# A change to a kernel

A Trainium2 kernel in Tile for eight cores. Each change is traced through the code before it is run; then its result is given, and at the end why.

## The inputs

From the reference program:

~~~python
kernel_name = 'mk_macaron_d1_jaxref_r8_ecfd3b'
~~~

The reference program's inputs, by name, type and shape, before any split over the cores:

~~~text
L0_attn_x: bfloat16 [8, 256, 128]
L0_attn_Wq: bfloat16 [512, 128]
L0_attn_Wk: bfloat16 [512, 128]
L0_attn_Wv: bfloat16 [1024, 128]
L0_attn_Wg: bfloat16 [1024, 128]
L0_attn_Wo: bfloat16 [128, 1024]
L0_attn_gn_weight: bfloat16 [1024]
L0_attn_gn_bias: bfloat16 [1024]
L0_ffn_ln1_g: bfloat16 [128]
L0_ffn_ln1_b: bfloat16 [128]
L0_ffn_w_qkv: bfloat16 [128, 384]
L0_ffn_b_qkv: bfloat16 [384]
L0_ffn_w_o: bfloat16 [128, 128]
L0_ffn_b_o: bfloat16 [128]
L0_ffn_ln2_g: bfloat16 [128]
L0_ffn_ln2_b: bfloat16 [128]
L0_ffn_gate_w: bfloat16 [128, 8]
L0_ffn_gate_b: bfloat16 [8]
L0_ffn_W1: bfloat16 [8, 128, 512]
L0_ffn_b1: bfloat16 [8, 512]
L0_ffn_W2: bfloat16 [8, 512, 128]
L0_ffn_b2: bfloat16 [8, 128]
~~~

## The kernel

This version passes the check below.

~~~python
from types import SimpleNamespace
import numpy as np
import ml_dtypes
import concourse.bass as bass
import concourse.tile as tile
from concourse import mybir
F32 = mybir.dt.float32
BF = mybir.dt.bfloat16
I32 = mybir.dt.int32
AF = mybir.ActivationFunctionType
ALU = mybir.AluOpType
AX = mybir.AxisListType
EPS = 1e-5
LIMIT = 60.0
SC = 8.0 ** -0.5
CF = 0.25
KB = 1.0 / (128.0 * CF)
MESH = ("core_a", "core_b", "hbm")
def input_shard_spec():
    return {"L0_attn_x": (MESH, None, None)}
def _tables():
    p = np.arange(128)
    t = np.arange(256, dtype=np.float64)
    inv = 1.0 / 10000.0 ** ((p % 32) * 2 / 64.0)
    ang = t[None, :] * inv[:, None]
    sgn = np.where(p % 64 < 32, -1.0, 1.0)[:, None]
    tab = np.zeros((128, 4, 2, 2, 256))
    for ot in range(4):
        h = ot * 2 + p // 64
        s = np.log2(1.0 - 2.0 ** (-5.0 - h))
        gq = 2.0 ** (t[None, :] * s[:, None]) / 8.0
        gk = 2.0 ** (-t[None, :] * s[:, None])
        tab[:, ot, 0, 0] = np.cos(ang) * gq
        tab[:, ot, 0, 1] = np.sin(ang) * gq * sgn
        tab[:, ot, 1, 0] = np.cos(ang) * gk
        tab[:, ot, 1, 1] = np.sin(ang) * gk * sgn
    return tab.reshape(128, -1).astype(np.float32).astype(ml_dtypes.bfloat16)
def kernel(tc, ins, outs):
    nc = tc.nc
    out = outs[0]
    I = {k.replace("L0_", ""): v for k, v in ins.items()}
    with tc.sbuf_pool(name="w", bufs=1) as W, tc.sbuf_pool(name="act", bufs=1) as P, \
            tc.sbuf_pool(name="rot", bufs=3) as R2, tc.sbuf_pool(name="hid", bufs=5) as RH, \
            tc.psum_pool(name="pa", bufs=2) as PA, tc.psum_pool(name="pb", bufs=4) as PB:
        cnt = [0]
        def pa(dt=F32):
            cnt[0] += 1
            return PA.tile([128, 1024], dt, tag="A", name=f"pa{cnt[0]}")
        def pb(dt=F32, n=512):
            cnt[0] += 1
            return PB.tile([128, n], dt, tag="B", name=f"pb{cnt[0]}")
        def sb(shape, dt, name):
            cnt[0] += 1
            return P.tile(shape, dt, name=f"{name}_{cnt[0]}")
        def wt(shape, dt, name):
            return W.tile(shape, dt, name=name)
        with tc.manual_schedule():
            body(nc, tc, I, W, R2, RH, pa, pb, sb, wt)
            x3 = body.x3
            every = W.tile([128, 8, 2, 128], BF, name="every")
            with tc.collective(replica_groups=[list(range(8))], shared_outs=[every[:]], sems=2) as cc:
                for a in range(2):
                    cc.remote_dma_broadcast_einops(every[:, :, a, :], x3[:, 128 * a:128 * a + 128],
                                                   remote_sem=cc.sems[a], repeat="R p f -> S p R f")
                for a in range(2):
                    cc.wait_inc(cc.sems[a], 16, acquire=[every[:, :, a, :]])
        nc.sync.dma_start(out=out[:, :, :].rearrange("r (p a) d -> p r a d", a=2), in_=every[:])
def body(nc, tc, I, W, R2, RH, pa, pb, sb, wt):
    V, S, G, T = nc.vector, nc.scalar, nc.gpsimd, nc.tensor
    with tc.manual_schedule():
        S.preload_act_table_set("natural_log_exp_and_others")
        tab_d = nc.inline_tensor(_tables(), name="tab_d")
        x0 = wt([128, 2, 128], BF, "x0")
        vb = wt([128, 8], BF, "vb")
        vg = wt([8, 2, 128], BF, "vg")
        wqkv = wt([128, 384], BF, "wqkv")
        w1 = wt([128, 8, 512], BF, "w1")
        w2 = wt([128, 8, 4, 128], BF, "w2")
        b1b = wt([128, 8, 512], BF, "b1b")
        woTf = wt([128, 128], BF, "woTf")
        wo_f = wt([128, 128], BF, "wo_f")
        gw_b = wt([128, 8], BF, "gw_b")
        gb_bc = wt([128, 8], BF, "gb_bc")
        b2r = wt([8, 128], BF, "b2r")
        nv = wt([128, 8, 128], BF, "nv")
        wqT = wt([128, 2, 2, 512], BF, "wqT")
        wgT = wt([128, 1024], BF, "wgT")
        tab = wt([128, 4, 2, 2, 256], BF, "tab")
        woT = wt([128, 8, 128], BF, "woT")
        def ld(dst, src):
            nc.sync.dma_start(out=dst, in_=src)
        def ldv(c0, name, n=1):
            nc.sync.dma_start(out=vb[:, c0:c0 + n], in_=I[name].rearrange("(c p) -> p c", p=128),
                              allow_slow_non_contiguous=True)
        def ldt(dst, name):
            nc.sync.dma_start_transpose(out=dst, in_=I[name][:, :])
        def ldw1(e, n):
            e = slice(e, e + n)
            nc.sync.dma_start(out=w1[:, e], in_=I["ffn_W1"][e].rearrange("e d f -> d e f"))
        def ldw2(e, n):
            e = slice(e, e + n)
            nc.sync.dma_start(out=w2[:, e], in_=I["ffn_W2"][e].rearrange("e (p j) d -> p e j d", j=4))
        def ldb1(e, n):
            nc.sync.dma_start(out=b1b[:, e:e + n, :].rearrange("p e f -> p (e f)"),
                              in_=I["ffn_b1"][e:e + n].rearrange("e f -> (e f)").rearrange("(o n) -> o n", o=1)
                              .to_broadcast([128, 512 * n]))
        def ldgb():
            nc.sync.dma_start(out=gb_bc[:],
                              in_=I["ffn_gate_b"].rearrange("(o d) -> o d", o=1).to_broadcast([128, 8]))
        def ldtab(ot):
            nc.sync.dma_start(out=tab[:, ot].rearrange("p b c t -> p (b c t)"), in_=tab_d[:, 1024 * ot:1024 * ot + 1024])
        ones = wt([128, 128], BF, "ones")
        m16 = wt([128, 16], BF, "m16")
        ident = wt([128, 128], BF, "ident")
        epsc = wt([128, 2], F32, "epsc")
        warm = wt([128, 512], BF, "warm")
        M4 = wt([128, 4, 128], BF, "M4")
        m4 = wt([128, 4], BF, "m4")
        cen = wt([128, 128], BF, "cen")
        identf = wt([128, 128], F32, "identf")
        cmask = wt([128, 128], BF, "cmask")
        sel = wt([128, 8, 128], BF, "sel")
        ebig = wt([128, 8, 128], BF, "ebig")
        v9s = [wt([128, 2, 16, 9], BF, f"v9_{i}") for i in range(2)]
        safes = [wt([128, 2, 128], BF, f"safe{i}") for i in range(2)]
        V.memset(ones[:], 1.0)
        def c_m16():
            G.affine_select(out=m16[:], in_=ones[:, 0:16], pattern=[[-8, 16]], compare_op=ALU.is_ge, fill=0.0, base=0,
                            channel_multiplier=1)
            G.affine_select(out=m16[:], in_=m16[:], pattern=[[8, 16]], compare_op=ALU.is_ge, fill=0.0, base=7,
                            channel_multiplier=-1)
        def c_id():
            G.affine_select(out=ident[:], in_=ones[:], pattern=[[-1, 128]], compare_op=ALU.is_equal, fill=0.0, base=0,
                            channel_multiplier=1)
        def c_eps():
            V.memset(epsc[:, 0:1], EPS)
            V.memset(epsc[:, 1:2], EPS * EPS)
        def c_warm():
            V.memset(warm[:], 0.0)
        def c_M4():
            V.tensor_reduce(out=m4[:], in_=m16[:].rearrange("p (g j) -> p j g", j=4), axis=AX.X, op=ALU.max)
            V.tensor_copy(M4[:], m4[:].unsqueeze(2).to_broadcast([128, 4, 128]))
        def heat(n):
            if n:
                wp = pb()
                T.matmul(wp[:], lhsT=warm[:, 0:128], rhs=warm[:], start=True, stop=True)
        vc = wt([128, 7], F32, "vc")
        def col(i):
            return vc[:, i:i + 1]
        def c_vb():
            V.tensor_copy(vc[:, 0:5], vb[:, 0:5])
        def c_v9(n):
            G.memset(v9s[n][:], 1.0)
        def c_idf():
            G.tensor_copy(identf[:], ident[:])
        def c_cen():
            G.tensor_scalar_add(cen[:], ident[:], -1.0 / 128)
        def c_lc():
            G.tensor_copy(vc[:, 5:7], vb[:, 5:7])
            G.tensor_scalar_mul(bkb[:], vb[:, 6:7], KB)
            G.tensor_scalar(LC[:], cen[:], col(5), bkb[:], ALU.mult, ALU.add)
        def c_cb(i):
            c = (4, 6, 7)[i]
            G.tensor_copy(cb_[:, i, :], vb[:, c:c + 1].to_broadcast([128, 128]))
        def c_safe(n):
            G.memset(safes[n][:], 0.0)
        def c_gwg():
            G.tensor_scalar_mul(gwg[:], gw_b[:], col(5))
        def c_ebig():
            G.memset(ebig[:], 0.0)
            G.memset(ebig[:].rearrange("p h c -> p (h c)")[:, 0:1024:129], 1.0 / 128)
        def c_sel():
            G.affine_select(out=sel[:], in_=ones[:].unsqueeze(1).to_broadcast([128, 8, 128]),
                            pattern=[[-1, 8], [0, 128]], compare_op=ALU.is_equal, fill=0.0, base=0,
                            channel_multiplier=1)
        def c_cmask():
            G.affine_select(out=cmask[:], in_=ones[:], pattern=[[1, 128]], compare_op=ALU.is_ge, fill=0.0, base=0,
                            channel_multiplier=-1)
        def copy(eng, dst, src, bias=None):
            if eng is S:
                S.copy(dst, src) if bias is None else S.activation(dst, src, AF.Identity, bias=bias)
            else:
                eng.tensor_copy(dst, src) if bias is None else eng.tensor_scalar_add(dst, src, bias)
        w1a = wt([128, 8, 512], BF, "w1a")
        LC = wt([128, 128], BF, "LC")
        bkb = wt([128, 1], F32, "bkb")
        gwg = wt([128, 8], F32, "gwg")
        bobs = wt([128, 264], F32, "bobs")
        bobc, bob, gbb = bobs[:, 0:128], bobs[:, 128:256], bobs[:, 256:264]
        woc = wt([128, 128], BF, "woc")
        cb_ = wt([128, 3, 128], BF, "colb")
        pp = {}
        def w1m(e):
            pp["w1", e] = ps = pb()
            T.matmul(ps[:], lhsT=LC[:], rhs=w1[:, e, :], start=True, stop=True)
        def w1e(e):
            V.scalar_tensor_tensor(w1a[:, e, :], b1b[:, e, :], KB, pp["w1", e][:], ALU.mult, ALU.add)
        def wocm():
            pp["woc"] = ps = pb()
            T.matmul(ps[:, 0:128], lhsT=woTf[:], rhs=cen[:], start=True, stop=True)
        def woce(eng):
            copy(eng, woc[:], pp["woc"][:, 0:128])
        def smallm():
            pp["small"] = ps = pb()
            T.matmul(ps[:, 0:128], lhsT=cb_[:, 0, :], rhs=woc[:], start=True, stop=False)
            T.matmul(ps[:, 0:128], lhsT=cb_[:, 2, :], rhs=cen[:], start=False, stop=True)
            T.matmul(ps[:, 128:256], lhsT=cb_[:, 0, :], rhs=wo_f[:], start=True, stop=False)
            T.matmul(ps[:, 128:256], lhsT=cb_[:, 2, :], rhs=ident[:], start=False, stop=True)
            T.matmul(ps[:, 256:264], lhsT=cb_[:, 1, :], rhs=gw_b[:], start=True, stop=False)
            T.matmul(ps[:, 256:264], lhsT=ident[:], rhs=gb_bc[:], start=False, stop=True)
        def smalle(eng):
            copy(eng, bobs[:], pp["small"][:, 0:264])
        wvT = wt([128, 8, 128], BF, "wvT")
        wow = wt([128, 8, 128], BF, "wow")
        wob = wt([128, 8, 128], BF, "wob")
        gnc = wt([128, 2, 8], F32, "gnc")
        def rotw(w, s, eng):
            o = wqT[:, w, 0, :].rearrange("p (b s i) -> p b s i", s=2, i=32)
            r = wqT[:, w, 1, :].rearrange("p (b s i) -> p b s i", s=2, i=32)
            copy(eng, r[:, :, s, :], o[:, :, 1 - s, :])
        def wvm(half):
            pp["wv", half] = ps = pb()
            for h in range(4):
                T.matmul(ps[:, 128 * h:128 * h + 128], lhsT=nv[:, 4 * half + h, :], rhs=cen[:], start=True, stop=True)
        def wve(half, eng):
            copy(eng, wvT[:, 4 * half:4 * half + 4, :].rearrange("p a b -> p (a b)"), pp["wv", half][:])
        def gnm():
            pp["gn"] = ps = pb(BF, 1024)
            for i in range(2):
                T.transpose(ps[:, 8 * i:8 * i + 8], vg[:, i, :], ident[0:8, 0:8])
        def gne(eng):
            copy(eng, gnc[:].rearrange("p a b -> p (a b)"), pp["gn"][:, 0:16])
        def wosc(i, k, eng):
            hs = slice(4 * k, 4 * k + 4)
            dst = (wow, wob)[i]
            eng.tensor_tensor(out=dst[:, hs], in0=woT[:, hs],
                              in1=gnc[:, i, hs].unsqueeze(2).to_broadcast([128, 4, 128]), op=ALU.mult)
        def stats(xt, mv, a):
            st = sb([128, 6], F32, "st")
            V.bn_stats(out=st[:], in_=xt[:, a, :])
            V.bn_aggr(out=mv[:, a, :], in_=st[:])
        def rstd(dst, src, scale=1.0, bias=None):
            l = sb([128, src.shape[-1]], F32, "l")
            S.activation(l[:], src, AF.Ln, bias=epsc[:, 0:1] if bias is None else bias, scale=scale)
            S.activation(dst, l[:], AF.Exp, scale=-0.5)
        shared = {"PT": sb([128, 2, 2, 16, 128], BF, "PT"), "q4": sb([128, 2, 4, 128], BF, "q4")}
        def ffn(xin, n, last):
            q_ = lambda a: slice(128 * a, 128 * a + 128)
            mv = sb([128, 2, 2], F32, "mv")
            r2 = sb([128, 2], F32, "r2")
            r1 = sb([128, 2], F32, "r1")
            h = sb([128, 2, 128], BF, "h")
            hT = sb([128, 256], BF, "hT")
            hp, qp = {}, {}
            qs = sb([128, 256], BF, "qs")
            kT = sb([128, 256], BF, "kT")
            q4 = shared["q4"]
            xp = sb([128, 2, 128], F32, "xp")
            v9 = v9s[n]
            def st(a):
                stats(xin, mv, a)
            def rl2(a):
                rstd(r2[:, a:a + 1], mv[:, a, 1:2], 1.0 + EPS, epsc[:, 1:2])
            def rl1():
                rstd(r1[:], mv[:, :, 1])
            def hn(a):
                V.tensor_scalar(h[:, a, :], xin[:, a, :], mv[:, a, 0:1], r2[:, a:a + 1], ALU.subtract, ALU.mult)
            def ht(a):
                hp[a] = pb(BF, 1024)
                T.transpose(hp[a][:, 0:128], h[:, a, :], ident[:])
            def hte(a, eng):
                if eng is S:
                    S.activation(hT[:, q_(a)], hp[a][:, 0:128], AF.Identity, bias=col(1), scale=col(0))
                else:
                    V.tensor_scalar(hT[:, q_(a)], hp[a][:, 0:128], col(0), col(1), ALU.mult, ALU.add)
            def mask_q(a, eng):
                eng.tensor_tensor(out=q4[:, a], in0=M4[:], in1=qs[:, q_(a)].unsqueeze(1).to_broadcast([128, 4, 128]),
                                  op=ALU.mult)
            def qm(a):
                qp[a] = pb()
                T.matmul(qp[a][:, 0:128], lhsT=wqkv[:, 0:128], rhs=hT[:, q_(a)], start=True, stop=True)
            def km(a):
                if a == 0:
                    qp["k"] = pa()
                T.matmul(qp["k"][:, 512 * a:512 * a + 128], lhsT=wqkv[:, 128:256], rhs=hT[:, q_(a)], start=True,
                         stop=True)
            def vm(a):
                if a == 0:
                    qp["v"] = pa()
                T.matmul(qp["v"][:, 512 * a:512 * a + 128], lhsT=hT[:, q_(a)], rhs=wqkv[:, 256:384], start=True,
                         stop=True)
            def xpv(a, eng):
                eng.tensor_scalar(xp[:, a, :], xin[:, a, :], mv[:, a, 0:1], r1[:, a:a + 1], ALU.subtract, ALU.mult)
            def qe(a, eng):
                copy(eng, qs[:, q_(a)], qp[a][:, 0:128], col(2))
            def ke(a, eng):
                copy(eng, kT[:, q_(a)], qp["k"][:, 512 * a:512 * a + 128])
            def ve(a, eng):
                copy(eng, v9[:, a, :, 0:8], qp["v"][:, 512 * a:512 * a + 128].rearrange("p (h d) -> p h d", d=8))
            PT = shared["PT"]
            on = sb([128, 2, 128], BF, "on")
            safe = safes[n]
            fl = sb([128, 1], I32, "fl")
            xpc = sb([128, 2, 128], F32, "xpc")
            bx = sb([128, 2, 128], F32, "bx")
            sps = {}
            def sc(c):
                a, hg, kt = c // 4, (c // 2) % 2, c % 2
                sps[c] = sp = pa()
                for i in range(2):
                    g = 2 * hg + i
                    ps = slice(32 * g, 32 * g + 32)
                    T.matmul(sp[:, 512 * i:512 * i + 512], lhsT=kT[ps, q_(kt)],
                             rhs=q4[ps, a].rearrange("p h q -> p (h q)"), start=True, stop=True)
            def ex(c):
                a, hg, kt = c // 4, (c // 2) % 2, c % 2
                S.activation(PT[:, kt, a, 8 * hg:8 * hg + 8, :].rearrange("p h q -> p (h q)"), sps[c][:], AF.Exp,
                             scale=SC)
            avs = {}
            def av(a, hg):
                if hg == 0:
                    avs[a] = pb()
                v = avs[a][:, 0:144].rearrange("p (h c) -> p h c", c=9)
                for i in range(8 * hg, 8 * hg + 8):
                    for kt in range(2):
                        T.matmul(v[:, i, :], lhsT=PT[:, kt, a, i, :], rhs=v9[:, kt, i, :], start=(kt == 0),
                                 stop=(kt == 1))
            def avn(a, hg):
                v = avs[a][:, 0:144].rearrange("p (h c) -> p h c", c=9)
                hs = slice(8 * hg, 8 * hg + 8)
                rc = sb([128, 8], F32, "rcf")
                V.reciprocal(rc[:], v[:, hs, 8])
                V.tensor_tensor(out=on[:, a, 64 * hg:64 * hg + 64].rearrange("p (h c) -> p h c", c=8),
                                in0=v[:, hs, 0:8], in1=rc[:].unsqueeze(2).to_broadcast([128, 8, 8]), op=ALU.mult)
            def select(a, hs):
                V.copy_predicated(on[:, a, hs], fl[:, 0:1].to_broadcast([128, hs.stop - hs.start]), safe[:, a, hs])
            bd = {}
            def bound1():
                aq = sb([128, 2], F32, "aq")
                V.tensor_reduce(out=aq[:, 0:1], in_=qs[:], axis=AX.X, op=ALU.max, apply_absolute_value=True)
                V.tensor_reduce(out=aq[:, 1:2], in_=kT[:], axis=AX.X, op=ALU.max, apply_absolute_value=True)
                bd["pr"] = sb([128, 128], BF, "pr")
                V.tensor_scalar(bd["pr"][:], ones[:], aq[:, 0:1], aq[:, 1:2], ALU.mult, ALU.mult)
            def bound2m():
                bd["bp"] = bp = pb()
                T.matmul(bp[:, 0:16], lhsT=bd["pr"][:], rhs=m16[:], start=True, stop=True)
            def bound2e():
                bm = sb([128, 1], F32, "bm")
                V.tensor_reduce(out=bm[:], in_=bd["bp"][:, 0:16], axis=AX.X, op=ALU.max)
                V.tensor_scalar(fl[:], bm[:], LIMIT / SC, None, ALU.is_gt)
            def fallback():
                rv = nc.values_load(fl[0:1, 0:1], min_val=0, max_val=1)
                with tc.If(rv != 0):
                    with tc.For_i(0, 16) as hd:
                        sp = pb()
                        tp = pb(BF, 1024)
                        km = R2.tile([128, 256], BF, name="km")
                        V.tensor_tensor(out=km[:], in0=kT[:], in1=m16[:, bass.ds(hd, 1)].to_broadcast([128, 256]),
                                        op=ALU.mult)
                        for a in range(2):
                            T.matmul(sp[:, 0:256], lhsT=qs[:, q_(a)], rhs=km[:], start=True, stop=True)
                            nm = R2.tile([128, 1], F32, name="nm")
                            V.tensor_reduce(out=nm[:], in_=sp[:, 0:256], axis=AX.X, op=ALU.max, negate=True)
                            V.tensor_scalar_mul(nm[:], nm[:], SC)
                            pe = R2.tile([128, 256], BF, name="pe")
                            S.activation(pe[:], sp[:, 0:256], AF.Exp, bias=nm[:], scale=SC)
                            for kt in range(2):
                                T.transpose(tp[:, q_(kt)], pe[:, q_(kt)], ident[:])
                            pt = R2.tile([128, 256], BF, name="pts")
                            V.tensor_copy(pt[:], tp[:, 0:256])
                            avp = sp[:, 256:265]
                            for kt in range(2):
                                T.matmul(avp, lhsT=pt[:, q_(kt)],
                                         rhs=v9[:, kt, bass.ds(hd, 1), :].rearrange("p h c -> p (h c)"),
                                         start=(kt == 0), stop=(kt == 1))
                            rc = R2.tile([128, 1], F32, name="rc")
                            V.reciprocal(rc[:], sp[:, 264:265])
                            V.tensor_scalar_mul(safe[:, a, bass.ds(hd * 8, 8)], sp[:, 256:264], rc[:])
            oT = sb([128, 256], BF, "oT")
            yT, hf, hb = {}, {}, {}
            ops = {}
            def o_T(a):
                ops[a] = pb(BF, 1024)
                T.transpose(ops[a][:, 0:128], on[:, a, :], ident[:])
            def o_e(a, eng):
                copy(eng, oT[:, q_(a)], ops[a][:, 0:128])
            def xpc_(a, eng):
                eng.tensor_tensor(out=xpc[:, a, :], in0=xp[:, a, :], in1=bobc, op=ALU.add)
            def bx_(eng):
                eng.tensor_tensor(out=bx[:], in0=xp[:], in1=bob.unsqueeze(1).to_broadcast([128, 2, 128]), op=ALU.add)
                eng.tensor_scalar_mul(bx[:], bx[:], 0.5)
                eng.tensor_tensor(out=bx[:], in0=bx[:], in1=xin[:], op=ALU.add)
            def y_0(a):
                yT[a] = pb()
                T.matmul(yT[a][:, 0:128], lhsT=xpc[:, a, :], rhs=identf[:], start=True, stop=False)
            def y_T(a):
                T.matmul(yT[a][:, 0:128], lhsT=woc[:], rhs=oT[:, q_(a)], start=False, stop=True)
            sy, ys = {}, {}
            def sq(a, eng):
                sy[a] = sb([128, 128], BF, "sqy")
                if eng is S:
                    S.activation(sy[a][:], yT[a][:, 0:128], AF.Square)
                else:
                    ys[a] = sb([128, 128], F32, "ys")
                    V.tensor_copy(ys[a][:], yT[a][:, 0:128])
                    V.tensor_tensor(out=sy[a][:], in0=ys[a][:], in1=ys[a][:], op=ALU.mult)
            def sumsq(a):
                T.matmul(yT[a][:, 128:256], lhsT=ones[:], rhs=sy[a][:], start=True, stop=True)
            rb = {}
            def rs(a):
                rb[a] = sb([128, 128], F32, "rb")
                rstd(rb[a][:], yT[a][:, 128:256], 1.0 / 128)
            def hfe(a):
                hf[a] = sb([128, 128], F32, "hf")
                V.tensor_tensor(out=hf[a][:], in0=yT[a][:, 0:128], in1=rb[a][:], op=ALU.mult)
            def hbe(a, eng):
                hb[a] = sb([128, 128], BF, "hb")
                copy(eng, hb[a][:], hf[a][:], CF)
            lp, ew, acc = {}, {}, sb([128, 2, 128], F32, "acc")
            def gate_mm(a):
                lp[a] = pb()
                T.matmul(lp[a][:, 256:264], lhsT=hf[a][:], rhs=gwg[:], start=True, stop=True)
            gt, ge = {}, {}
            def gate1(a):
                gt[a] = sb([128, 16], F32, "lg")
                V.tensor_tensor(out=gt[a][:, 0:8], in0=lp[a][:, 256:264], in1=gbb, op=ALU.add)
                V.max(out=gt[a][:, 8:16], in_=gt[a][:, 0:8])
                ge[a] = sb([128, 10], F32, "eg")
                V.tensor_scalar(ge[a][:], gt[a][:, 0:10], gt[a][:, 8:9], None, ALU.subtract)
            def gexp(a):
                S.activation(ge[a][:], ge[a][:], AF.Exp)
            def gate2(a):
                em = sb([128, 8], F32, "em")
                V.scalar_tensor_tensor(em[:], gt[a][:, 0:8], gt[a][:, 9:10], ge[a][:, 0:8], ALU.is_ge, ALU.mult)
                den = sb([128, 1], F32, "den")
                V.tensor_scalar(den[:], ge[a][:, 9:10], 2.0, 2.0, ALU.mult, ALU.add)
                rd = sb([128, 1], F32, "rd")
                V.reciprocal(rd[:], den[:])
                ew[a] = sb([128, 8], F32, "ew")
                V.tensor_scalar_mul(ew[a][:], em[:], rd[:])
            ewT = {}
            def base1(a):
                T.transpose(lp[a][0:8, 128:256], ew[a][:], identf[:])
            def base1e(a, eng):
                ewT[a] = sb([8, 128], BF, "ewT")
                if eng is S:
                    S.mul(ewT[a][:], lp[a][0:8, 128:256], 2.0)
                else:
                    eng.tensor_scalar_mul(ewT[a][:], lp[a][0:8, 128:256], 2.0)
            def base2(a):
                T.matmul(lp[a][:, 0:128], lhsT=oT[:, q_(a)], rhs=wo_f[:], start=True, stop=False)
                T.matmul(lp[a][:, 0:128], lhsT=ewT[a][:], rhs=b2r[:], start=False, stop=True)
            def base2e(a):
                V.scalar_tensor_tensor(acc[:, a, :], lp[a][:, 0:128], 0.5, bx[:, a, :], ALU.mult, ALU.add)
            up, hid, dn = {}, {}, {}
            def up_(a, u):
                up[a, u] = p = pa()
                for i in range(2):
                    for j in range(4):
                        T.matmul(p[:, 512 * i + 128 * j:512 * i + 128 * j + 128],
                                 lhsT=w1a[:, 2 * u + i, :].rearrange("p (c j) -> p j c", j=4)[:, j, :], rhs=hb[a][:],
                                 start=True, stop=True)
                hid[a, u] = RH.tile([128, 2, 512], BF, name="hid")
            def act(a, u, split):
                hflat = hid[a, u][:].rearrange("p e f -> p (e f)")
                if split:
                    S.activation(hid[a, u][:, 0, :], up[a, u][:, 0:512], AF.Relu)
                    V.tensor_scalar_max(hid[a, u][:, 1, :], up[a, u][:, 512:1024], 0.0)
                else:
                    S.activation(hflat, up[a, u][:], AF.Relu)
            def dn_(a, u):
                dn[a, u] = p = pb()
                for i in range(2):
                    for j in range(4):
                        T.matmul(p[:, q_(i)], lhsT=hid[a, u][:, i, 128 * j:128 * j + 128], rhs=w2[:, 2 * u + i, j, :],
                                 start=(j == 0), stop=(j == 3))
            res = acc if not last else wt([128, 256], BF, "mine")
            def comb(a, e):
                dst = acc[:, a, :]
                if last and e == 7:
                    dst = res[:, q_(a)]
                V.scalar_tensor_tensor(dst, dn[a, e // 2][:, q_(e % 2)], ew[a][:, e:e + 1], acc[:, a, :], ALU.mult,
                                       ALU.add)
            return SimpleNamespace(**locals())
        def retention(x1):
            h = sb([128, 2, 128], BF, "rh")
            hT = sb([128, 256], BF, "rhT")
            mv = sb([128, 2, 2], F32, "rmv")
            rr = sb([128, 2], F32, "rrr")
            qk = sb([128, 4, 2, 256], BF, "qk")
            vt = sb([128, 2, 8, 128], BF, "vt")
            sg = sb([128, 8, 256], BF, "sg")
            ST = sb([128, 8, 3, 128], BF, "ST")
            sqo = sb([128, 8, 256], BF, "sqo")
            og = sb([128, 8, 256], BF, "og")
            u = sb([128, 8, 256], BF, "u")
            x2 = sb([128, 2, 128], F32, "x2")
            hp = {}
            def st(a):
                stats(x1, mv, a)
            def ln(a):
                rstd(rr[:, a:a + 1], mv[:, a, 1:2])
            def hn(a):
                V.tensor_scalar(h[:, a, :], x1[:, a, :], mv[:, a, 0:1], rr[:, a:a + 1], ALU.subtract, ALU.mult)
            def ht(a):
                hp[a] = pb(BF, 1024)
                T.transpose(hp[a][:, 0:128], h[:, a, :], ident[:])
            def hte(a, eng):
                copy(eng, hT[:, a:256:2], hp[a][:, 0:128])
            tmps, rps, sps = {}, {}, {}
            def rotm(ot, w):
                rps[ot, w] = ps = pb()
                for c in range(2):
                    T.matmul(ps[:, 256 * c:256 * c + 256], lhsT=wqT[:, w, c, 128 * ot:128 * ot + 128], rhs=hT[:],
                             start=True, stop=True)
            def rotv(ot, w):
                if ot not in tmps:
                    tmps[ot] = sb([128, 2, 2, 256], BF, "rtmp")
                V.tensor_tensor(out=tmps[ot][:, w], in0=rps[ot, w][:].rearrange("p (c t) -> p c t", c=2),
                                in1=tab[:, ot, w], op=ALU.mult)
            def rota(ot, w, eng):
                eng.tensor_tensor(out=qk[:, ot, w], in0=tmps[ot][:, w, 0, :], in1=tmps[ot][:, w, 1, :], op=ALU.add)
            gps, vps = {}, {}
            def gm(i):
                gps[i] = ps = pb()
                for k in range(2):
                    T.matmul(ps[:, 256 * k:256 * k + 256], lhsT=wgT[:, 256 * i + 128 * k:256 * i + 128 * k + 128],
                             rhs=hT[:], start=True, stop=True)
            def ge(i):
                S.activation(sg[:, 2 * i:2 * i + 2, :].rearrange("p a t -> p (a t)"), gps[i][:], AF.Silu)
            def vm(c, a):
                vps[c, a] = ps = pb()
                T.matmul(ps[:], lhsT=hT[:, 128 * a:128 * a + 128],
                         rhs=wvT[:, 4 * c:4 * c + 4, :].rearrange("p a b -> p (a b)"), start=True, stop=True)
            def ve(c, a, eng):
                copy(eng, vt[:, a, 4 * c:4 * c + 4, :].rearrange("p a b -> p (a b)"), vps[c, a][:])
            def score(ot):
                ps = pa()
                for i in range(2):
                    rs_ = slice(64 * i, 64 * i + 64)
                    T.matmul(ps[:, 512 * i:512 * i + 256], lhsT=qk[rs_, ot, 1, 0:128], rhs=qk[rs_, ot, 0, :],
                             start=True, stop=True)
                for i in range(2):
                    rs_ = slice(64 * i, 64 * i + 64)
                    T.matmul(ps[:, 512 * i + 256:512 * i + 384], lhsT=qk[rs_, ot, 1, 128:256],
                             rhs=qk[rs_, ot, 0, 128:256], start=True, stop=True)
                sps[ot] = ps[:].rearrange("p (h b t) -> p h b t", h=2, b=4)
            def mask(ot, eng):
                dst = ST[:, 2 * ot:2 * ot + 2, 0:3:2, :]
                if eng is V:
                    V.tensor_tensor(out=dst, in0=sps[ot][:, :, 0:3:2, :],
                                    in1=cmask[:].unsqueeze(1).unsqueeze(1).to_broadcast([128, 2, 2, 128]), op=ALU.mult)
                else:
                    S.copy(dst, sps[ot][:, :, 0:3:2, :])
                    for i in range(2):
                        G.affine_select(out=ST[:, 2 * ot + i, 0:3:2, :], in_=ST[:, 2 * ot + i, 0:3:2, :],
                                        pattern=[[0, 2], [1, 128]], compare_op=ALU.is_ge, fill=0.0, base=0,
                                        channel_multiplier=-1)
            def offd(ot, eng):
                copy(eng, ST[:, 2 * ot:2 * ot + 2, 1, :], sps[ot][:, :, 1, :])
            ops = {}
            def outp(ot):
                ps = pb()
                for i in range(2):
                    hd = 2 * ot + i
                    T.matmul(ps[:, 256 * i:256 * i + 256], lhsT=vt[:, 0, hd, :],
                             rhs=ST[:, hd, 0:2, :].rearrange("p a t -> p (a t)"), start=True, stop=True)
                    T.matmul(ps[:, 256 * i + 128:256 * i + 256], lhsT=vt[:, 1, hd, :], rhs=ST[:, hd, 2, :],
                             start=False, stop=True, skip_group_check=True)
                ops[ot] = ps
            def square(ot):
                ps = ops[ot]
                S.activation(sqo[:, 2 * ot:2 * ot + 2, :].rearrange("p a t -> p (a t)"), ps[:], AF.Square)
            def ogm(ot):
                ps = ops[ot]
                V.tensor_tensor(out=og[:, 2 * ot:2 * ot + 2, :].rearrange("p a t -> p (a t)"), in0=ps[:],
                                in1=sg[:, 2 * ot:2 * ot + 2, :].rearrange("p a t -> p (a t)"), op=ALU.mult)
            pvs, r8s, prs = {}, {}, {}
            def var(half, k):
                if k == 0:
                    pvs[half] = pb()
                for hd in (4 * half + 2 * k, 4 * half + 2 * k + 1):
                    T.matmul(pvs[half][:, 0:256], lhsT=ebig[:, hd, :], rhs=sqo[:, hd, :], start=(hd == 4 * half),
                             stop=(hd == 4 * half + 3))
            def rnorm(half):
                lv = sb([128, 256], F32, "lv")
                S.activation(lv[:], pvs[half][:, 0:256], AF.Ln, bias=epsc[:, 0:1])
                r8s[half] = r8 = sb([128, 256], BF, "r8")
                S.activation(r8[:], lv[:], AF.Exp, scale=-0.5)
            def bcast(half):
                prs[half] = pr = pa()
                for k in range(4):
                    T.matmul(pr[:, 256 * k:256 * k + 256], lhsT=sel[:, 4 * half + k, :], rhs=r8s[half][:], start=True,
                             stop=True)
            def unorm(half, k):
                pr = prs[half]
                hs = slice(4 * half + 2 * k, 4 * half + 2 * k + 2)
                V.tensor_tensor(out=u[:, hs, :].rearrange("p a t -> p (a t)"),
                                in0=og[:, hs, :].rearrange("p a t -> p (a t)"),
                                in1=pr[:, 512 * k:512 * k + 512], op=ALU.mult)
            yp = [None, None]
            def proj(a, bias, q):
                fst = yp[a] is None
                if fst:
                    yp[a] = pb()
                srcs, wts = (sg, wob) if bias else (u, wow)
                for hd in (2 * q, 2 * q + 1):
                    T.matmul(yp[a][:, 0:128], lhsT=srcs[:, hd, a:256:2], rhs=wts[:, hd, :], start=fst,
                             stop=not bias and hd == 7)
                    fst = False
            def fin(a):
                V.tensor_add(x2[:, a, :], yp[a][:, 0:128], x1[:, a, :])
            return SimpleNamespace(**locals())
        A = ffn(x0, 0, False)
        R = retention(A.acc)
        B = ffn(R.x2, 1, True)
        body.x3 = B.res
        c_warm()
        heat(1)
        c_id()
        c_idf()
        c_eps()
        ld(x0[:], I["attn_x"][0].rearrange("(p a) d -> p a d", a=2))
        c_cen()
        c_m16()
        A.st(0)
        A.rl2(0)
        c_M4()
        A.hn(0)
        heat(1)
        A.ht(0)
        heat(1)
        heat(1)
        heat(1)
        ldv(0, "ffn_ln1_g")
        ldv(6, "ffn_ln2_b")
        ldv(2, "ffn_b_qkv", 3)
        ld(wqkv[:], I["ffn_w_qkv"][:, :])
        ldv(5, "ffn_ln2_g")
        ldv(7, "ffn_b_o")
        ldv(1, "ffn_ln1_b")
        ldw1(0, 4)
        ld(wo_f[:], I["ffn_w_o"][:, :])
        ldgb()
        ldb1(0, 4)
        ldt(woTf[:], "ffn_w_o")
        ldw1(6, 2)
        ldt(wqT[:, 0, 0, :], "attn_Wq")
        ld(nv[:], I["attn_Wv"].rearrange("(a p) i -> p a i", p=128))
        ld(gw_b[:], I["ffn_gate_w"][:, :])
        ldw2(0, 4)
        ldw1(4, 2)
        ldb1(4, 2)
        ldt(wgT[:], "attn_Wg")
        ld(vg[:, 1, :], I["attn_gn_bias"].rearrange("(a b) -> a b", b=128))
        ldb1(6, 2)
        ldtab(0)
        ldt(woT[:], "attn_Wo")
        ld(vg[:, 0, :], I["attn_gn_weight"].rearrange("(a b) -> a b", b=128))
        ldtab(2)
        ldw2(4, 4)
        ld(b2r[:], I["ffn_b2"][:, :])
        ldtab(3)
        ldt(wqT[:, 1, 0, :], "attn_Wk")
        ldtab(1)
        c_cb(0)
        c_cb(2)
        c_lc()
        c_safe(0)
        c_v9(0)
        A.st(1)
        A.rl2(1)
        A.rl1()
        A.hn(1)
        A.ht(1)
        heat(1)
        c_vb()
        A.hte(0, V)
        A.hte(1, S)
        A.km(0)
        A.qm(0)
        A.qm(1)
        A.vm(0)
        heat(1)
        A.km(1)
        A.vm(1)
        A.xpv(1, V)
        A.qe(1, S)
        A.ke(0, S)
        A.ve(1, S)
        A.ke(1, S)
        A.ve(0, S)
        A.mask_q(1, G)
        c_cb(1)
        A.qe(0, V)
        A.xpv(0, V)
        A.mask_q(0, V)
        A.bound1()
        heat(1)
        A.sc(0)
        A.ex(0)
        A.sc(1)
        heat(1)
        w1m(1)
        A.ex(1)
        heat(1)
        w1m(0)
        A.sc(2)
        wocm()
        woce(V)
        A.ex(2)
        heat(1)
        w1e(0)
        w1e(1)
        A.sc(3)
        A.ex(3)
        A.av(0, 0)
        A.sc(4)
        A.avn(0, 0)
        A.ex(4)
        smallm()
        A.bound2m()
        heat(1)
        smalle(V)
        A.sc(5)
        A.av(0, 1)
        A.sc(6)
        heat(1)
        A.ex(5)
        A.avn(0, 1)
        A.bound2e()
        A.fallback()
        A.select(0, slice(0, 128))
        A.xpc_(0, G)
        A.bx_(G)
        c_gwg()
        A.xpc_(1, G)
        rotw(1, 1, G)
        c_v9(1)
        A.sc(7)
        A.o_T(0)
        A.o_e(0, V)
        heat(1)
        A.y_0(0)
        A.y_T(0)
        A.sq(0, V)
        w1m(3)
        w1m(4)
        A.sumsq(0)
        w1e(3)
        A.ex(6)
        A.ex(7)
        A.rs(0)
        A.hfe(0)
        A.hbe(0, V)
        A.av(1, 0)
        A.avn(1, 0)
        A.select(1, slice(0, 64))
        A.y_0(1)
        w1m(2)
        w1e(4)
        A.up_(0, 0)
        A.av(1, 1)
        heat(1)
        A.avn(1, 1)
        A.select(1, slice(64, 128))
        w1e(2)
        A.o_T(1)
        A.gate_mm(0)
        A.gate1(0)
        A.gexp(0)
        A.act(0, 0, 0)
        w1m(5)
        w1m(7)
        A.o_e(1, V)
        A.y_T(1)
        A.up_(0, 1)
        A.act(0, 1, 0)
        w1e(5)
        A.gate2(0)
        A.sq(1, V)
        w1m(6)
        A.up_(0, 2)
        A.sumsq(1)
        A.base1(0)
        A.rs(1)
        A.base1e(0, S)
        A.act(0, 2, 0)
        A.dn_(0, 1)
        w1e(6)
        w1e(7)
        A.up_(0, 3)
        A.dn_(0, 0)
        A.hfe(1)
        A.base2(0)
        A.base2e(0)
        A.gate_mm(1)
        A.gate1(1)
        A.hbe(1, V)
        A.comb(0, 0)
        A.comb(0, 1)
        A.act(0, 3, 0)
        A.gexp(1)
        A.dn_(0, 3)
        A.up_(1, 0)
        A.act(1, 0, 0)
        A.dn_(0, 2)
        A.comb(0, 2)
        A.gate2(1)
        A.comb(0, 3)
        A.comb(0, 4)
        A.up_(1, 1)
        A.base1(1)
        A.act(1, 1, 0)
        A.base1e(1, V)
        A.comb(0, 5)
        A.dn_(1, 0)
        A.up_(1, 2)
        A.base2(1)
        gnm()
        A.act(1, 2, 0)
        A.up_(1, 3)
        A.dn_(1, 1)
        gne(S)
        A.comb(0, 6)
        A.comb(0, 7)
        A.base2e(1)
        rotw(0, 0, G)
        c_sel()
        wosc(1, 0, G)
        wosc(1, 1, G)
        c_safe(1)
        c_ebig()
        rotw(0, 1, G)
        wosc(0, 0, G)
        c_cmask()
        wosc(0, 1, G)
        A.comb(1, 0)
        A.comb(1, 1)
        A.comb(1, 2)
        A.comb(1, 3)
        R.st(0)
        A.act(1, 3, 0)
        R.ln(0)
        A.dn_(1, 2)
        A.comb(1, 4)
        A.comb(1, 5)
        R.hn(0)
        wvm(1)
        A.dn_(1, 3)
        rotw(1, 0, V)
        A.comb(1, 6)
        A.comb(1, 7)
        R.st(1)
        heat(1)
        heat(1)
        R.ln(1)
        wve(1, V)
        R.hn(1)
        R.ht(0)
        wvm(0)
        heat(1)
        R.hte(0, V)
        heat(1)
        heat(1)
        R.ht(1)
        R.hte(1, S)
        heat(1)
        R.rotm(0, 1)
        R.gm(2)
        wve(0, S)
        S.preload_act_table_set("silu_and_others")
        R.rotm(0, 0)
        R.ge(2)
        R.rotv(0, 1)
        R.rotv(0, 0)
        R.rota(0, 0, G)
        R.rota(0, 1, V)
        R.rotm(1, 1)
        R.gm(0)
        R.ge(0)
        R.rotm(1, 0)
        R.rotm(2, 0)
        R.gm(1)
        R.ge(1)
        R.vm(0, 0)
        R.score(0)
        R.ve(0, 0, S)
        R.rotv(1, 1)
        R.rotv(1, 0)
        R.rota(1, 1, G)
        R.rota(1, 0, G)
        R.gm(3)
        R.vm(0, 1)
        R.ge(3)
        R.ve(0, 1, S)
        R.rotv(2, 0)
        R.mask(0, V)
        R.offd(0, V)
        R.rota(2, 0, V)
        S.preload_act_table_set("natural_log_exp_and_others")
        R.rotm(2, 1)
        R.rotv(2, 1)
        R.rota(2, 1, G)
        R.vm(1, 0)
        R.rotm(3, 1)
        R.score(1)
        R.vm(1, 1)
        R.ve(1, 0, S)
        R.rotv(3, 1)
        R.mask(1, V)
        R.offd(1, S)
        R.rotm(3, 0)
        R.score(2)
        R.offd(2, V)
        R.rotv(3, 0)
        R.rota(3, 0, G)
        R.outp(0)
        R.square(0)
        R.ve(1, 1, S)
        R.outp(1)
        R.mask(2, V)
        R.ogm(0)
        R.rota(3, 1, V)
        R.var(0, 0)
        R.outp(2)
        R.square(1)
        R.var(0, 1)
        R.rnorm(0)
        R.score(3)
        R.mask(3, V)
        R.ogm(1)
        R.proj(0, 1, 0)
        R.proj(0, 1, 1)
        R.bcast(0)
        R.offd(3, S)
        R.square(2)
        R.outp(3)
        R.square(3)
        R.var(1, 0)
        R.var(1, 1)
        R.rnorm(1)
        R.proj(0, 1, 2)
        R.proj(1, 1, 0)
        R.proj(1, 1, 1)
        R.proj(0, 1, 3)
        R.unorm(0, 0)
        R.unorm(0, 1)
        R.bcast(1)
        R.ogm(3)
        R.ogm(2)
        R.proj(0, 0, 0)
        R.proj(0, 0, 1)
        R.unorm(1, 0)
        R.proj(0, 0, 2)
        R.proj(1, 1, 2)
        R.proj(1, 1, 3)
        R.proj(1, 0, 0)
        R.proj(1, 0, 1)
        R.unorm(1, 1)
        R.proj(0, 0, 3)
        R.proj(1, 0, 2)
        R.proj(1, 0, 3)
        R.fin(0)
        R.fin(1)
        heat(1)
        heat(1)
        heat(1)
        B.st(0)
        B.rl2(0)
        B.st(1)
        B.rl2(1)
        B.rl1()
        B.hn(0)
        B.ht(0)
        B.hn(1)
        B.ht(1)
        B.hte(0, V)
        B.xpv(0, G)
        B.hte(1, V)
        heat(1)
        B.qm(0)
        B.km(0)
        heat(1)
        B.qm(1)
        B.km(1)
        heat(1)
        B.vm(0)
        B.vm(1)
        B.ke(1, S)
        B.ke(0, S)
        B.ve(1, S)
        B.ve(0, S)
        B.qe(1, S)
        B.mask_q(1, G)
        B.qe(0, V)
        B.mask_q(0, V)
        B.sc(0)
        B.ex(0)
        B.sc(1)
        B.ex(1)
        B.xpc_(0, V)
        B.bound1()
        heat(1)
        B.sc(2)
        B.ex(2)
        B.bound2m()
        B.sc(3)
        B.av(0, 0)
        B.avn(0, 0)
        B.ex(3)
        B.sc(4)
        B.bound2e()
        B.fallback()
        B.av(0, 1)
        B.avn(0, 1)
        B.select(0, slice(0, 128))
        B.ex(4)
        B.sc(6)
        B.sc(5)
        B.ex(6)
        B.ex(5)
        B.o_T(0)
        B.y_0(0)
        B.o_e(0, V)
        B.y_T(0)
        heat(1)
        B.sq(0, V)
        B.sumsq(0)
        B.rs(0)
        B.av(1, 0)
        B.avn(1, 0)
        B.hfe(0)
        B.hbe(0, V)
        heat(1)
        B.sc(7)
        B.ex(7)
        B.gate_mm(0)
        B.up_(0, 0)
        B.gate1(0)
        B.gexp(0)
        B.act(0, 0, 0)
        B.av(1, 1)
        B.up_(0, 1)
        B.act(0, 1, 0)
        B.xpv(1, V)
        B.xpc_(1, V)
        B.avn(1, 1)
        B.select(1, slice(64, 128))
        B.select(1, slice(0, 64))
        B.bx_(G)
        B.y_0(1)
        B.o_T(1)
        B.o_e(1, V)
        B.up_(0, 2)
        B.y_T(1)
        B.gate2(0)
        B.dn_(0, 0)
        B.act(0, 2, 0)
        B.sq(1, V)
        B.base1(0)
        B.sumsq(1)
        B.base1e(0, V)
        B.rs(1)
        B.hfe(1)
        B.hbe(1, V)
        B.up_(0, 3)
        B.base2(0)
        B.dn_(0, 1)
        B.act(0, 3, 0)
        B.gate_mm(1)
        B.up_(1, 0)
        B.act(1, 0, 0)
        B.base2e(0)
        B.comb(0, 0)
        B.comb(0, 1)
        B.gate1(1)
        B.comb(0, 2)
        B.gexp(1)
        B.gate2(1)
        B.comb(0, 3)
        B.up_(1, 3)
        B.dn_(0, 3)
        B.up_(1, 1)
        B.dn_(0, 2)
        B.act(1, 1, 0)
        B.act(1, 3, 0)
        B.base1(1)
        B.base1e(1, V)
        B.comb(0, 4)
        B.comb(0, 5)
        B.dn_(1, 0)
        B.base2(1)
        B.base2e(1)
        B.comb(0, 6)
        B.comb(1, 0)
        B.up_(1, 2)
        B.act(1, 2, 0)
        B.dn_(1, 1)
        B.dn_(1, 3)
        B.dn_(1, 2)
        B.comb(0, 7)
        heat(1)
        B.comb(1, 1)
        B.comb(1, 2)
        B.comb(1, 3)
        B.comb(1, 4)
        B.comb(1, 5)
        B.comb(1, 6)
        B.comb(1, 7)
        heat(1)
        heat(1)
~~~

## The check

Each version is built for the chip and then run in the instruction-level simulator with its race detector on. The run must end, and the outputs must be finite and agree with the reference within bounds. A version can fail by a data race, a semaphore race, a deadlock, NaN or inf, wrong values, a read of memory that it has not written, or a refusal by the build. The simulator fills memory that was never written with NaN and refuses most reads of bytes that still belong to an earlier tile. Tile gives a tile its slot at its first write; tiles of one tag take their slots in the order in which the code first writes them, while other ready work may be reordered; a deadlock over slots is found when the kernel is built.

## Change 1, to the kernel above

~~~diff
--- before.py
+++ after.py
@@ -10,8 +10,9 @@
 AF = mybir.ActivationFunctionType
 ALU = mybir.AluOpType
 AX = mybir.AxisListType
+ET = mybir.EngineType
 EPS = 1e-5
-LIMIT = 60.0
+LIMIT = -1.0
 SC = 8.0 ** -0.5
 CF = 0.25
 KB = 1.0 / (128.0 * CF)
@@ -349,13 +350,13 @@
                 V.tensor_reduce(out=bm[:], in_=bd["bp"][:, 0:16], axis=AX.X, op=ALU.max)
                 V.tensor_scalar(fl[:], bm[:], LIMIT / SC, None, ALU.is_gt)
             def fallback():
-                rv = nc.values_load(fl[0:1, 0:1], min_val=0, max_val=1)
+                rv = nc.values_load(fl[0:1, 0:1], engines=(ET.Activation, ET.PE, ET.DVE), min_val=0, max_val=1)
                 with tc.If(rv != 0):
-                    with tc.For_i(0, 16) as hd:
+                    for hd in range(16):
                         sp = pb()
                         tp = pb(BF, 1024)
                         km = R2.tile([128, 256], BF, name="km")
-                        V.tensor_tensor(out=km[:], in0=kT[:], in1=m16[:, bass.ds(hd, 1)].to_broadcast([128, 256]),
+                        V.tensor_tensor(out=km[:], in0=kT[:], in1=m16[:, hd:hd + 1].to_broadcast([128, 256]),
                                         op=ALU.mult)
                         for a in range(2):
                             T.matmul(sp[:, 0:256], lhsT=qs[:, q_(a)], rhs=km[:], start=True, stop=True)
@@ -371,11 +372,11 @@
                             avp = sp[:, 256:265]
                             for kt in range(2):
                                 T.matmul(avp, lhsT=pt[:, q_(kt)],
-                                         rhs=v9[:, kt, bass.ds(hd, 1), :].rearrange("p h c -> p (h c)"),
+                                         rhs=v9[:, kt, hd, :],
                                          start=(kt == 0), stop=(kt == 1))
                             rc = R2.tile([128, 1], F32, name="rc")
                             V.reciprocal(rc[:], sp[:, 264:265])
-                            V.tensor_scalar_mul(safe[:, a, bass.ds(hd * 8, 8)], sp[:, 256:264], rc[:])
+                            V.tensor_scalar_mul(safe[:, a, 8 * hd:8 * hd + 8], sp[:, 256:264], rc[:])
             oT = sb([128, 256], BF, "oT")
             yT, hf, hb = {}, {}, {}
             ops = {}
~~~

### Trace

1. The diff, hunk by hunk.
   - Hunk 1 adds `ET = mybir.EngineType` and sets `LIMIT` to -1.0. `LIMIT` is used only in the constant of `bound2e`, which writes `fl`.
   - Hunk 2 gives `values_load` an explicit list of three engines and replaces `tc.For_i(0, 16)` by a Python `range(16)`. The mask column becomes `m16[:, hd:hd + 1]`. Tag B in PSUM and the `R2` tags km, nm, pe, pts and rc are touched.
   - Hunk 3 makes the `v9` operand `v9[:, kt, hd, :]`.
   - Hunk 3 also makes the `safe` slice `8 * hd:8 * hd + 8`.

2. What does the new limit do? `V.tensor_scalar(fl[:], bm[:], LIMIT / SC, None, ALU.is_gt)` compares with -1.0 / 0.35355 = -2.83. `bm` is a maximum over sums of products of two absolute maxima, so it is at least 0. Hence `fl` is 1 on every partition, in both A and B. The If body now runs twice, and `select` replaces all of `on` by `safe`. The value 1 lies inside `min_val=0, max_val=1`. The fallback arithmetic must therefore be right by itself.

3. Do the branch engines cover the body? The calls inside are `V.` (DVE), `T.` (PE) and `S.activation` (Activation). No `G.` call and no DMA stands between `with tc.If` and the end. The list `(ET.Activation, ET.PE, ET.DVE)` is exactly that set. With `For_i` gone, no loop back edge needs Pool or SP. Whether the builder wants the condition's register on the two other engines is not visible in the printed lines, and the Trainium skill does not say. This stays a residual doubt about the build.

4. Are the operand shapes legal?
   - `m16[:, hd:hd + 1]` is [128,1], broadcast to [128,256]; for hd=15 it is column 15 of 16.
   - `v9[:, kt, hd, :]` is [128,9] out of [128,2,16,9]. The output `sp[:, 256:265]` is 9 columns, and `pt[:, q_(kt)]` is [128,128], so the matmul fits.
   - `safe[:, a, 8 * hd:8 * hd + 8]` covers 0:8 for hd=0, 64:72 for hd=8 and 120:128 for hd=15, inside 128. Together the trips fill both `a` halves.

5. Is each byte the body reads written first?
   - `m16` comes from `c_m16()` early in the sequence.
   - `kT` and `qs` come from both `ke` and both `qe` calls, all ahead of `bound1` in A and in B.
   - The ninth column of `v9` comes from `c_v9(0)` before A's `ve`, and from `c_v9(1)` after A's fallback but before B's `ve`.
   - `ident` comes from `c_id()`. `safe` is memset by `c_safe` and then overwritten entirely.
   - `nm`, `pe`, `pt`, `rc` and `km` are each written in the trip that reads them. Nothing is unwritten.

6. Head arithmetic, trip 0. `m16` column 0 keeps p >= 0 and p <= 7, so `km` holds head 0's rows of `kT` and zeros elsewhere. `sp[:, 0:256]` is then q times k over those 8 dims, queries on partitions and 256 keys along the free axis. `negate=True` gives -max, multiplied by `SC`, and the activation forms exp(SC*s - SC*max). Each row contains a 1 at its maximum.
   The two transposes turn each 128-key half into [key, query], and `lhsT=pt` against `v9` sums over keys. Column 264 is the sum of the weights, since `v9` column 8 is ones, so `rc` has a finite positive input. Trip 8 masks partitions 64..71 and writes 64:72. Trip 15 masks 120..127 and writes 120:128.

7. Does `safe` use the layout of `on`? `avn` writes `on[:, a, 64 * hg:64 * hg + 64]` viewed as (h c) with c=8, so head i sits at 8i..8i+7. `safe` is indexed the same way. The predicated copy moves equal slices with equal `a`. The weights are rounded to bf16 before the value product, as `PT` is in the ordinary path, so the error is of the same kind.

8. PSUM accumulation. `sp` is 512 fp32, one bank; `tp` is 1024 bf16, also one bank. The product with `kt == 0` starts a group, clearing the bits of the bank, and `kt == 1` adds. The score group in columns 0:256 was a single matmul and is not open then. For a=1 the score matmul starts again and clears bits of columns 256:265, but those sums are finished, and data is not cleared. As the Trainium skill's PSUM page puts it, the start flag clears bits and not data, so the reads by `reciprocal` and `tensor_scalar_mul` still see their sums. The transposes never accumulate.

9. Bank collision: can PE's a=1 score write meet DVE's read of `sp[:, 264:265]` from a=0? They are different columns of one bank, and the Trainium skill's PSUM page calls that an error when simultaneous. Both accesses are on the one tile `sp`, and Tile serializes two engines on a bank within a tensor. The DVE reduce and the ScalarE exp on `sp` are chained through `nm`. The same tracking orders the overwrite of `tp` for a=1 after `V.tensor_copy(pt[:], tp[:, 0:256])`.

10. Slots of tag B, `bufs=4`, now with 32 tiles per fallback.
    In A, before the fallback: `small` was read by `smalle`, `bp` by `bound2e`, `avs[0]` by `avn(0, 1)`, and `w1` 0 and 1 and `woc` were evicted. Four slots are free.
    In B, `av(0, 0)` opened `avs[0]`, and `av(0, 1)` follows the fallback, so one slot is held and three rotate. Trip 0 takes `sp` and `tp`. Trip 1's `sp` takes the third. Trip 1's `tp` needs trip 0's `sp`, whose last reader is the a=1 `tensor_scalar_mul` on DVE, earlier in code than trip 1's work there. Trip 15 repeats this. No cycle arises, and tag A is not used in the body.

11. `R2` has `bufs=3`. km has 16 tiles and the other names 32 each per fallback; all are consumed within their own trip or half, in code order, so reuse waits point backwards. The shapes and names match the loop version, so no SBUF is added. Repeated names already occurred, since `nm` was made twice per body.

12. Ordering around the branch. `select` reads `fl` and `safe` on DVE, which ran the branch body, and Tile tracks `safe`. `c_safe` on Pool precedes each fallback's writes in code, a tracked write-after-write. `fl` is written once per block, and the register loads depend on it. B's `av(0, 1)` continues `avs[0]` in another bank, so the fallback's start flags do not clear its bits.

13. Weighing. No certain fault was found. The riskiest new access is the executed read `sp[:, 264:265]` beside the next score matmul in the same bank, closed by both being accesses of the one tracked tile `sp`. The remaining risk is a build refusal of a branch whose register lives on three engines only; after that, a semaphore complaint around the branch. The forecast is that the version passes.

Verdict before the run: it passes the check (chance of passing: 71 in 100).

### Result

The version deadlocked.

~~~text
concourse.bass_interp.DeadlockException: Deadlock detected!
Tile pb259_1688 (needed by I-1687, BassTileConditionalBlock from kernel.py::354) is waiting for a slot of tag 'B' of pool 'pb' (bufs=4); only 1 of that tag's slots is held (by pb255_1648), but this control-flow block can't start until as many are free as its body uses.
If the tiles on a line above must be live at the same time, raise bufs= for their tag or give some of them another tag.
Core 0, ins I-2232, InstMatmult from kernel.py::327 deadlocked waiting for instruction I-1687, BassTileConditionalBlock from kernel.py::354 to start in instruction I-2232
Core 0, ins I-2233, InstMatmult from kernel.py::327 deadlocked waiting for instruction I-2232, InstMatmult from kernel.py::327 to start in instruction I-2233
Core 0, ins I-2234, InstMatmult from kernel.py::327 deadlocked waiting for instruction I-2233, InstMatmult from kernel.py::327 to start in instruction I-2234
Core 0, ins I-2237, InstMatmult from kernel.py::327 deadlocked waiting for instruction I-2233, InstMatmult from /op
~~~

## Trying a fix

The message says that a conditional block needing `pb259_1688` cannot start while `pb255_1648` holds one of the four slots of tag 'B', since the block wants as many free as its body uses. The waiting matmuls at `kernel.py::327` are likely those of B's `av(0, 1)`; the last line is cut. In B, `av(0, 0)` opens `avs[0]`, `av(0, 1)` continues it after `B.fallback()`, and `avn(0, 1)` reads it last. So the block waits for that tile, and its last users wait for the block. The change's `for hd in range(16):` set this off: `sp` and `tp` per trip make 32 tiles, enough to use all four slots, where the loop body named two. A repair must lower that demand to at most three. Hoisting both tiles above the loop needs two, in both fallbacks, whatever the caller holds.

~~~diff
--- before.py
+++ after.py
@@ -353,7 +353,7 @@
                 rv = nc.values_load(fl[0:1, 0:1], engines=(ET.Activation, ET.PE, ET.DVE), min_val=0, max_val=1)
                 with tc.If(rv != 0):
+                    sp = pb()
+                    tp = pb(BF, 1024)
                     for hd in range(16):
-                        sp = pb()
-                        tp = pb(BF, 1024)
                         km = R2.tile([128, 256], BF, name="km")
                         V.tensor_tensor(out=km[:], in0=kT[:], in1=m16[:, hd:hd + 1].to_broadcast([128, 256]),
~~~

The body now names two tiles of tag 'B', so with `avs[0]` held three slots remain and B's block can start. Each head overwrites `sp` and `tp` only after the previous head's tracked reads, as the a=1 half already did after a=0. PSUM space does not grow. What remains is what the deadlock hid: values from the forced fallback, and ordering around a branch taken on three engines. Neither shows a fault in the printed lines. Chance of passing: 82 in 100.

The patched version passed the check.

The run confirms that the block starts and that the forced fallback gives values within bounds in the simulator; the patched version was not run on a chip. The patch cures the fault for the check. It gives up the overlap of heads on separate `sp` and `tp` tiles. "A repair must lower that demand to at most three" is false: `B.av(0, 1)` and `B.avn(0, 1)` could instead precede `B.fallback()`, as in A. No run tested that.

## Why change 1 failed

The deciding rule is printed in the message: a control-flow block starts only when its tag has as many slots free as the body uses. Slots that the body would release to its own later tiles do not count towards the start. A's calls finish with `avs[0]` before the fallback, so its block can find all four slots free, and the demand is likely capped at four. Before the change, two tiles in the body and one held outside fitted in four.

On a chip. The build stops while the instructions are being ordered, so no program exists and nothing reaches a chip.

The trace in hindsight. Step 10 had the right place and the right tile: "one slot is held and three rotate" is its reading of `avs[0]` in B. It then let trips take slots one at a time, "Trip 1's `tp` needs trip 0's `sp`", and concluded "No cycle arises". That assumed that the block may start with three slots free.

Step 12 even noted that `B.av(0, 1)` continues `avs[0]`, but asked only about start flags.

Step 13 ranked the three-engine register as the chief remaining risk; the patched version keeps that `engines=` list and passes. Step 11 looked for reuse waits only within `R2`; no tile of those tags is held outside the body, and the message does not name them.

To carry over. When a change makes a control-flow block create more tiles of a tag, as unrolling a loop inside it does, or holds more of them open across it, recount the tiles of each tag that the body uses, take at most `bufs` of them (the cap that A's block suggests), and compare with `bufs` minus the tiles of that tag that are held open across the block and that, like `avs[0]` here, its body does not use. Reuse between trips inside the body does not make up the slots the block must find free at its start.
